# A change to a kernel

A Trainium2 kernel in raw Bass. Each change is traced through the code before it is run; then its result is given, and at the end why.

## The inputs

From the reference program:

~~~python
kernel_name = 'mk_seq_preln_d2_jaxref_r8_32ae03'
~~~

The reference program's inputs, by name, type and shape:

~~~text
L0_attn_x: float32 [8, 256, 256]
L0_attn_W: float32 [256, 256]
L0_attn_g1: float32 [16]
L0_attn_g2: float32 [16]
L0_attn_g3: float32 [16]
L0_ffn_gate_w: float32 [4, 256]
L0_ffn_w1: float32 [4, 512, 256]
L0_ffn_w3: float32 [4, 512, 256]
L0_ffn_w2: float32 [4, 256, 512]
L0_ffn_sw1: float32 [256, 256]
L0_ffn_sw3: float32 [256, 256]
L0_ffn_sw2: float32 [256, 256]
L1_attn_Wk: float32 [256, 256]
L1_attn_Wv: float32 [256, 256]
L1_attn_Wr: float32 [256, 256]
L1_attn_Wo: float32 [256, 256]
L1_attn_tm_k: float32 [1, 1, 256]
L1_attn_tm_v: float32 [1, 1, 256]
L1_attn_tm_r: float32 [1, 1, 256]
L1_attn_time_decay: float32 [256]
L1_attn_time_first: float32 [256]
L1_attn_ln_g: float32 [256]
L1_attn_ln_b: float32 [256]
L1_ffn_gate_w: float32 [8, 256]
L1_ffn_gate_b: float32 [8]
L1_ffn_w1: float32 [8, 512, 256]
L1_ffn_b1: float32 [8, 512]
L1_ffn_w2: float32 [8, 256, 256]
L1_ffn_b2: float32 [8, 256]
~~~

## The kernel

This version passes the check below. Parts that the changes do not touch are left out, as marked.

~~~python
from contextlib import ExitStack, contextmanager
import numpy as np
import concourse.bass as bass
from concourse import mybir
ALU = mybir.AluOpType
ACT = mybir.ActivationFunctionType
F32 = mybir.dt.float32
F32R = mybir.dt.float32r
AX_X = mybir.AxisListType.X
P = 128
B, T, D = 8, 256, 256
TOK = B * T
NT = TOK // P
KB = D // P
S = T // P
NH, DH = 16, 16
NP = NH // 2
LN_EPS = 1e-5
RMS_EPS = 1.1920928955078125e-07
def f32(ap):
    return ap.bitcast(F32)
def at_least(eng, semaphore, value):
    if not (isinstance(value, int) and value <= 0):
        eng.wait_ge(semaphore, value)
def upto(value, most):
    return min(value, most) if isinstance(value, int) else value
def split_product(pe, out, lhs, rhs, k_blocks):
    steps = [(a, c, k) for k in range(k_blocks) for a, c in ((0, 0), (0, 1), (1, 0))]
# ... lines 29 to 39 stand in the diff
    m = Names()
    sb = lambda name, shape, dt=F32: ctx.enter_context(nc.sbuf_tensor(name, shape, dt))
    m.x_res = sb("x_res", [P, NT, D])
    m.ident = sb("ident", [P, P])
    m.bn6 = sb("bn6", [P, NT, 6])
    m.mv = sb("mv", [P, NT, 2])
    m.var_eps = sb("var_eps", [P, NT])
    m.rstd = sb("rstd", [P, NT])
    m.neg_half = sb("neg_half", [P, 512])
    m.upper = sb("upper", [P, P])
    m.ones = sb("ones", [P, P])
    m.ones_r = sb("ones_r", [P, P], F32R)
    m.count_up = sb("count_up", [P, P])
    m.group_starts = sb("group_starts", [P, NT])
    m.token = sb("token", [P, 2 * NT])
    m.neg_row = sb("neg_row", [P, 1])
    m.expert_less = {tag: sb(f"expert_less_{tag}", [P, e]) for tag, e in (("f0", 4), ("f1", 8))}
    m.banks = ctx.enter_context(nc.psum_tensor("banks", [P, 8, 512], F32))
    return m
def attention_phase(nc, m, A, ctx):
    SMALL_BOUND = 60.0
    NQ, QH = 4, 4
    NB = QH * S
    SUMS_ON_DVE = NB - S
    I32 = mybir.dt.int32
    sb = lambda name, shape, dt=F32: ctx.enter_context(nc.sbuf_tensor(f"a_{name}", shape, dt))
    sem = lambda name: nc.alloc_semaphore(f"a_{name}")
    ints = {n: sb(f"int_{n}", [P, w], I32) for n, w in
            (("count_up", P), ("group_starts", NT), ("token", 2 * NT), ("neg_row", 1), ("f0", 4), ("f1", 8))}
    w_stage, wt = sb("w_stage", [P, KB, D]), sb("wt", [P, KB, D])
    w_g3 = sb("w_g3", [P, KB, D])
# ... lines 71 to 77 left out
    xn = sb("xn", [P, S, D])
# ... lines 79 to 87 left out
    ytmp, ytok = sb("ytmp", [P, S, QH, DH]), sb("ytok", [P, 2, S, D])
    yt = sb("yt", [P, KB, T])
    (x_rest, wt_here, g_here, w_here, id_zero, id_ready, half_ready, upper_ready, iota_done,
     prep, gq_ready, col_ready, xn_ready, xt_in, xt_ready, wt_in, wt_ready, ms_in, ms_ready, rr_found, rr_ready, rr_in,
     u_ready, v_in, v_ready, q_first, q_ready, s_ready, max_found, max_ready, exp_done, turned_in, turned_ready, sum_done, rs_done,
     vr_ready, av_done, outt_ready, yraw_in, ytmp_done, ytok_done, yt_in, yt_ready, proj_in, x1_done, bn_done, aggr_done,
     eps_done, rstd_done, row_done, mean_done, w_ready) = (
# ... lines 95 to 98 left out
        "vr_ready av_done outt_ready yraw_in ytmp_done ytok_done yt_in yt_ready proj_in x1_done bn_done aggr_done "
        "eps_done rstd_done row_done mean_done w_ready".split())
    x_first = [sem(f"x{b}_here") for b in range(2)]
    own, early = m.banks[:, 0, :], m.banks[:, 1, :]
    av = lambda n: m.banks[:, 2 + n % 2, 0:T]
    yraw = lambda n: m.banks[:, 2 + n % 2, T:2 * T]
    scores = m.banks[:, 4:8, :].rearrange("p i (s t) -> p i s t", s=S)
# ... lines 106 to 109 left out
    def schedule(w):
# ... lines 111 to 115 left out
        for b in range(1, 4):
            w.level(b)
# ... lines 118 to 126 left out
        for b in range(4, B):
            w.level(b)
# ... lines 129 to 142 left out
        for b in range(B):
            for p in range(NQ):
# ... lines 145 to 180 left out
                if p == 3:
                    if b > 0:
                        w.copy_y(b - 1)
                        w.project(b - 1)
# ... lines 185 to 189 left out
        last = NQ * B - 1
        for step in (w.take_out, w.rows, w.collect):
            step(last)
        for step in (w.turn_y, w.copy_y, w.project):
            step(B - 1)
# ... lines 195 to 205 left out
    class Work:
        def __init__(self, maxima):
            self.maxima = maxima
        def level(self, b): pass
# ... lines 210 to 234 left out
        def project(self, b): pass
        def add(self, b, s): pass
# ... lines 237 to 250 left out
    def _(pe):
        class PE(Work):
# ... lines 253 to 285 left out
            def turn_u(self, b):
                pe.wait_ge(u_ready, whole(b))
                for s in range(S):
                    for k in range(KB):
                        last = pe.transpose(own[:, s * D + k * P:s * D + (k + 1) * P],
                                            ut[:, b % 2, k, s * P:(s + 1) * P], m.ident[:])
                last.then_inc(v_in, 1)
            def score(self, n):
# ... lines 294 to 301 left out
                for s in range(S):
                    for i in range(QH):
                        rows = slice(32 * i, 32 * i + 32)
# ... lines 305 to 345 left out
            def project(self, b):
# ... lines 347 to 349 left out
                for s in range(S):
                    for k in range(KB):
                        last = pe.matmul(own[:, s * D:(s + 1) * D], yt[:, k, s * P:(s + 1) * P], w_g3[:, k, :],
# ... lines 353 to 359 left out
    def _(act):
        class Act(Work):
            def copy_x(self, b):
                act.wait_ge(xt_in, b + 1)
                at_least(act, wt_in, b)
                act.activation(xt[:].rearrange("p k t -> p (k t)"), early, ACT.Copy).then_inc(xt_ready, 1)
            def copy_w(self, b):
# ... lines 367 to 370 left out
                act.activation(wt_x[:, b % 2].rearrange("p k t -> p (k t)"), early, ACT.Copy).then_inc(wt_ready, 1)
            def make_q(self, b, half):
# ... lines 373 to 377 left out
                for e in range(2):
                    last = act.activation(qt[:, b % 2, e, half, :], ut[:, b % 2, half, :], ACT.Copy,
# ... lines 380 to 403 left out
            def turn_e(self, n):
                if self.maxima:
                    act.wait_ge(turned_in, n + 1)
                    at_least(act, av_done, n)
                    act.activation(turned[:], scores.rearrange("p i s t -> p (i s) t"), ACT.Copy).then_inc(turned_ready, 1)
            def take_out(self, n):
                act.wait_ge(av_done, n + 1)
                at_least(act, yraw_in, n - 1)
                act.activation(outt[:, n % 2, :], av(n), ACT.Copy).then_inc(outt_ready, 1)
            def copy_y(self, b):
                act.wait_ge(yt_in, b + 1)
                at_least(act, proj_in, b)
                act.activation(yt[:].rearrange("p k t -> p (k t)"), own, ACT.Copy).then_inc(yt_ready, 1)
# ... lines 417 to 419 left out
    def _(dve):
        class Dve(Work):
# ... lines 422 to 424 left out
            def level(self, b):
                if b < 2:
                    dve.wait_ge(x_first[b], 16)
                elif b == 2:
                    dve.wait_ge(x_rest, 16)
                self.aggregate(b)
            def aggregate(self, b):
                two = slice(S * b, S * b + S)
                for t in range(S * b, S * b + S):
                    last = dve.bn_stats(m.bn6[:, t, :], m.x_res[:, t, :])
                last.then_inc(bn_done, 1)
                self.counted += 1
                dve.wait_ge(bn_done, self.counted)
                for t in range(S * b, S * b + S):
                    last = dve.bn_aggr(m.mv[:, t, :], m.bn6[:, t, :])
                last.then_inc(aggr_done, 1)
                dve.wait_ge(aggr_done, self.counted)
                dve.tensor_scalar(m.var_eps[:, two], m.mv[:, two, 1], LN_EPS, None, ALU.add).then_inc(eps_done, 1)
            def stats(self, b):
                dve.wait_ge(x1_done, b + 1 if b + 1 < B else B - 1 + S)
                self.aggregate(b)
# ... lines 446 to 498 left out
            def ratio(self, n):
# ... lines 500 to 503 left out
                here = slice(NB * p, NB * p + NB)
# ... lines 505 to 526 left out
            def add(self, b, half):
                if half is None:
                    dve.wait_ge(proj_in, S * b + S)
                    two = m.x_res[:, S * b:S * b + S, :]
                    dve.tensor_tensor(two, two, own.rearrange("p (s c) -> p s c", s=S), ALU.add).then_inc(x1_done, 1)
                else:
                    dve.wait_ge(proj_in, S * b + S)
                    one = m.x_res[:, S * b + half, :]
                    dve.tensor_tensor(one, one, own[:, half * D:(half + 1) * D], ALU.add).then_inc(x1_done, 1)
# ... lines 536 to 544 left out
        dve.tensor_copy(m.ones_r[:], m.ones[:])
        start = Start()
        start.level(0)
# ... lines 548 to 556 left out
    def _(pool):
        class Pool(Work):
            def deviations(self, two):
                pool.tensor_tensor(m.rstd[:, two], m.var_eps[:, two], m.neg_half[:, two], ALU.pow).then_inc(rstd_done, 1)
            def norm(self, b):
                if b < 3:
                    pool.wait_ge(eps_done, b + 1)
                    self.deviations(slice(S * b, S * b + S))
                pool.wait_ge(rstd_done, min(b + 1, 4))
                at_least(pool, xt_in, b)
                for s in range(S):
                    t = S * b + s
                    last = pool.tensor_scalar(xn[:, s, :], m.x_res[:, t, :], m.mv[:, t, 0:1],
                                              m.rstd[:, t:t + 1], ALU.subtract, ALU.mult)
                last.then_inc(xn_ready, 1)
            def roots(self):
                pool.wait_ge(eps_done, B)
                self.deviations(slice(S * 3, NT))
            def stats(self, b):
                pool.wait_ge(eps_done, B + b + 1)
                self.deviations(slice(S * b, S * b + S))
            def root(self, b):
                pool.wait_ge(ms_ready, b + 1)
                for half in halves(b):
                    part = lambda tile: tile if half is None else tile.rearrange("p (s k h) -> p k s h", s=S, k=KB)[:, half]
                    pool.tensor_tensor(part(rr[:]), part(ms_eps[:]), part(m.neg_half[:, 0:S * NH]), ALU.pow).then_inc(rr_found, 1)
# ... lines 583 to 587 left out
                    else:
                        for s in range(S):
                            at = slice(s * NH + half * NH // KB, s * NH + (half + 1) * NH // KB)
# ... lines 591 to 602 left out
        pool.memset(m.neg_half[:], -0.5).then_inc(half_ready, 1)
# ... lines 604 to 626 left out
class Mixture:
    def __init__(self, tag, experts, hidden, gated, shared, slope, lin_bias):
# ... lines 629 to 633 left out
        self.hb = hidden // P
def mixture_memory(nc, v, ctx):
# ... lines 636 to 642 left out
    if v.lin_bias:
        k.b1, k.b2 = sb("b1", [P, v.experts, 2 * v.hidden]), sb("b2", [P, v.experts, D], F32R)
    k.xn_dram = nc.dram_tensor(f"{v.tag}_xn", [TOK + 1, D], F32).ap()
    k.y_dram = nc.dram_tensor(f"{v.tag}_y", [2 * TOK + v.tiles * P, D], F32).ap()
    return k
def mixture_weights(nc, v, k, ctx):
    sb = lambda name, shape: ctx.enter_context(nc.sbuf_tensor(f"{v.tag}_{name}", shape, F32R))
    k.w13 = [[sb(f"w13_{part}{kb}", [P, v.experts, 2 * v.hidden]) for kb in range(KB)] for part in ("hi", "lo")]
    k.w2 = [[sb(f"w2_{part}{hb}", [P, v.experts, D]) for hb in range(v.hb)] for part in ("hi", "lo")]
def router_phase(nc, m, A, v, k, ctx):
    E, HS = v.experts, 256
# ... lines 654 to 656 left out
    xn = sb("xn", [P, 2, S, D])
    xt = sb("xt", [P, 2, KB, S * P])
    gate = sb("gate", [P, KB, E])
    gate_b = sb("gate_b", [P, E])
    w_shapes = ((KB, 2 * v.hidden), (v.hb, D))
    w_kinds = ((0,), (1,)) if 2 * E == B else ((0, 1), (0, 1))
    stages = {(kind, z): sb(f"stage{kind}{z}", [P, *w_shapes[kind]]) for z in range(2) for kind in w_kinds[z]}
    if v.shared:
        s13, s2 = sb("s13", [P, KB, 2 * HS]), sb("s2", [P, HSB, D])
        th, s1, h = (sb(n, [P, 2, HSB * S * P]) for n in ("th", "s1", "h"))
    if v.lin_bias:
        bias_stage2 = sb("bias2", [2, E, D])
# ... lines 669 to 679 left out
    spare = sb("spare", [1, D])
    w_dram = (A["w13T"].rearrange("e (k p) n -> p e k n", p=P), A["w2T"].rearrange("e (k p) n -> p e k n", p=P))
    w_parts = (k.w13, k.w2)
# ... lines 683 to 716 left out
    def _(sp):
        sp.dma_start(gate[:], A["gateT"].rearrange("(k p) n -> p k n", p=P)).then_inc(small_here, 16)
        if v.lin_bias:
            sp.dma_start(gate_b[:], A["gate_b"].rearrange("(o d) -> o d", o=1).broadcast_to([P, E])).then_inc(small_here, 16)
            sp.dma_start(bias_stage2[:], A["b2"].rearrange("(o e) n -> o e n", o=1).broadcast_to([2, E, D])).then_inc(small_here, 16)
# ... lines 722 to 748 left out
    def _(pool):
        pool.memset(spare[:], 0.0).then_inc(spare_zero, 1)
        if v.lin_bias:
            pool.memset(f32(k.b2[:]), 0.0).then_inc(bias_zero, 1)
    @block.tensor
    def _(pe):
        class PE(Work):
            def turn(self, c, z):
                pe.wait_ge(xn_ready, c + 1)
                at_least(pe, xt_ready, c)
                for kb in range(KB):
                    for s in range(S):
                        last = pe.transpose(m.banks[:, 0, (kb * S + s) * P:(kb * S + s + 1) * P],
                                            xn[:, z, s, kb * P:(kb + 1) * P], m.ident[:])
                last.then_inc(xt_in_psum, 1)
            def products(self, c, z):
                pe.wait_ge(xt_ready, c + 1)
                at_least(pe, lg_done, c)
                for s in range(S):
                    for kb in range(KB):
                        last = pe.matmul(m.banks[:, 1, s * E:(s + 1) * E], xt[:, z, kb, s * P:(s + 1) * P], gate[:, kb, :],
                                         start=(kb == 0), stop=(kb == KB - 1))
                last.then_inc(lg_in_psum, 1)
                if v.shared:
                    at_least(pe, h_done, c - 1)
                    for j in range(2):
                        for hb in range(HSB):
                            col = j * HS + hb * P
                            for kb in range(KB):
                                last = pe.matmul(m.banks[:, 2 + 2 * z + j, hb * S * P:(hb + 1) * S * P], s13[:, kb, col:col + P],
                                                 xt[:, z, kb, :], start=(kb == 0), stop=(kb == KB - 1))
                    last.then_inc(up_done, 1)
            def down(self, c, z):
                pe.wait_ge(h_done, c + 1)
                at_least(pe, added, c)
                for s in range(S):
                    for hb in range(HSB):
                        last = pe.matmul(m.banks[:, 6 + z, s * D:(s + 1) * D],
                                         h[:, z, hb * S * P + s * P:hb * S * P + (s + 1) * P], s2[:, hb, :],
                                         start=(hb == 0), stop=(hb == HSB - 1))
# ... lines 789 to 794 left out
    def _(act):
        class Act(Work):
            def turn(self, c, z):
                act.wait_ge(xt_in_psum, c + 1)
                at_least(act, up_done, c - 1)
                act.activation(xt[:, z].rearrange("p k t -> p (k t)"), m.banks[:, 0, :], ACT.Copy).then_inc(xt_ready, 1)
            def products(self, c, z):
                if v.shared:
                    act.wait_ge(up_done, c + 1)
                    at_least(act, s1_done, c - 1)
                    act.activation(th[:, z], m.banks[:, 2 + 2 * z, :], ACT.Tanh, scale=v.slope / 2).then_inc(th_done, 1)
            def weights(self, c, z, half):
                for kind in w_kinds[z]:
                    act.wait_ge(stage_here[kind, z], 16 * (half + 1))
                    for row, part in enumerate(w_parts[kind][0]):
                        last = act.activation(part[:, expert_at(c, half), :], stages[kind, z][:, row:row + 1, :], ACT.Copy)
# ... lines 811 to 814 left out
    def _(dve):
        class Dve(Work):
            def norm(self, c, z, half):
# ... lines 818 to 820 left out
                for s in range(S):
                    at = bass.ds(S * c + s, 1)
                    last = dve.tensor_scalar(xn[:, z, s:s + 1, :], m.x_res[:, at, :], m.mv[:, at, 0],
                                             m.rstd[:, at], ALU.subtract, ALU.mult)
                last.then_inc(xn_ready, 1)
            def products(self, c, z):
                dve.wait_ge(lg_in_psum, c + 1)
                out = k.logits[:, :, bass.ds(S * c, S)]
                lg = m.banks[:, 1, 0:S * E].rearrange("p (s e) -> p e s", s=S)
# ... lines 830 to 834 left out
                if v.shared:
                    dve.wait_ge(th_done, c + 1)
                    at_least(dve, h_done, c - 1)
                    dve.scalar_tensor_tensor(out=s1[:, z], in0=th[:, z], scalar=1.0, in1=m.banks[:, 2 + 2 * z, :],
# ... lines 839 to 841 left out
                    dve.scalar_tensor_tensor(out=h[:, z], in0=s1[:, z], scalar=0.5, in1=m.banks[:, 3 + 2 * z, :],
                                             op0=ALU.mult, op1=ALU.mult).then_inc(h_done, 1)
            def down(self, c, z):
                dve.wait_ge(down_done, c + 1)
                two = m.x_res[:, bass.ds(S * c, S), :]
                dve.tensor_tensor(two, two, m.banks[:, 6 + z, :].rearrange("p (s c) -> p s c", s=S), ALU.add).then_inc(added, 1)
# ... lines 848 to 855 left out
        if v.lin_bias:
            flat = lambda t: t[0:2].rearrange("p e n -> p (e n)")
            dve.wait_ge(bias_zero, 1)
            dve.tensor_copy(k.b2[0:2], bias_stage2[:]).then_inc(bias_done, 1)
            dve.wait_ge(bias_done, 1)
            dve.scalar_tensor_tensor(out=flat(k.b2), in0=f32(flat(k.b2)), scalar=m.neg_row[0:2, 0:1], in1=flat(bias_stage2),
                                     op0=ALU.mult, op1=ALU.add).then_inc(bias_done, 1)
        schedule(dve, Dve())
def rank_phase(nc, m, v, k, ctx):
    E, NTL = v.experts, v.tiles
# ... lines 866 to 870 left out
    lg2, both, ex, diff, ex2 = (sb("lg2", [P, E, NT]), sb("both", [P, E, NT]), sb("ex", [P, E, NT]),
                                sb("diff", [P, NT]), sb("ex2", [P, NT]))
    total = sb("total", [P, NT])
    count, before, zeros = sb("count", [P, E, NT]), sb("before", [P, E, NT]), sb("zeros", [P, E * NT])
# ... lines 875 to 885 left out
    step, scalar_step, picks, ranked, rows_ready, listed, zeros_ready, tiles_known, first_plane = (
        sem(n) for n in "step scalar_step picks ranked rows_ready listed zeros_ready tiles_known first_plane".split())
# ... lines 888 to 895 left out
    def _(act):
# ... lines 897 to 900 left out
        act.activation(tile_tok[:, 0:NT, 1, :], tile_oh[:, 0:NT, :], ACT.Copy, scale=-1.0).then_inc(first_plane, 1)
    @block.tensor
    def _(pe):
        pe.wait_ge(ranked, 1)
        flat = both[:].rearrange("p e t -> p (e t)")
        pe.matmul(m.banks[:, 0, 0:E * NT], m.upper[:], flat, start=True, stop=True)
        pe.matmul(m.banks[:, 1, 0:E * NT], m.ones[:], flat, start=True, stop=True).then_inc(listed, 1)
        pe.wait_ge(rows_ready, 1)
        for j in range(2 * NT):
            last = pe.matmul(m.banks[:, 2, 0:NTL], row_oh[:, j, :], tile_tok[:, j, 0, :],
# ... lines 911 to 913 left out
        for j in range(NT):
            last = pe.matmul(m.banks[:, 3, 0:NTL], row_oh[:, j, :], tile_tok[:, j, 1, :],
# ... lines 916 to 918 left out
    def _(dve):
        done = [0]
        def then(ins):
            done[0] += 1
            ins.then_inc(step, 1)
            dve.wait_ge(step, done[0])
# ... lines 925 to 951 left out
        then(dve.tensor_copy(flat(count), m.banks[:, 1, 0:E * NT]))
# ... lines 953 to 961 left out
        then(dve.tensor_tensor(flat(rank), m.banks[:, 0, 0:E * NT], flat(before), ALU.add))
# ... lines 963 to 984 left out
        token, plane = m.banks[:, 2, 0:NTL], m.banks[:, 3, 0:NTL]
        then(dve.tensor_scalar(k.token_of[:], token, float(TOK), None, ALU.add))
        then(dve.scalar_tensor_tensor(out=unused[:], in0=token, scalar=0.0, in1=neg_spare[:],
                                      op0=ALU.is_equal, op1=ALU.mult))
        dve.wait_ge(listed, 3)
        then(dve.scalar_tensor_tensor(out=unused[:], in0=plane, scalar=float(TOK), in1=unused[:],
                                      op0=ALU.mult, op1=ALU.subtract))
        then(dve.scalar_tensor_tensor(out=k.slot_of[:], in0=unused[:], scalar=2.0 * TOK, in1=token,
                                      op0=ALU.add, op1=ALU.add))
def expert_phase(nc, m, v, k, ctx, block, A, r):
    HB, NTL, HID = v.hb, v.tiles, v.hidden
    GB, YB, SCATTER_LAG = 6, 8, 3
    sb = lambda name, shape, dt=F32: ctx.enter_context(nc.sbuf_tensor(f"{v.tag}x_{name}", shape, dt))
    sem = lambda name: nc.alloc_semaphore(f"{v.tag}x_{name}")
    xg = sb("xg", [P, GB, D])
    xt_hi, xt_lo = sb("xt_hi", [P, 2, KB * P], F32R), sb("xt_lo", [P, 2, KB * P], F32R)
    th, s1, h = (sb(n, [P, 2, HID]) for n in ("th", "s1", "h"))
    if v.lin_bias:
        hb1 = sb("hb1", [P, 2, 2 * HID])
    ht_hi, ht_lo = sb("ht_hi", [P, 2, HID], F32R), sb("ht_lo", [P, 2, HID], F32R)
    yout = sb("yout", [P, YB, D])
    (xt_in_psum, xth, xtl, up_done, hb1_done, th_done, s1_done, h_done, ht_in_psum, hth, htl, down_done, y_done) = (
        sem(n) for n in
        "xt_in_psum xth xtl up_done hb1_done th_done s1_done h_done ht_in_psum hth htl down_done y_done".split())
    up_read = hb1_done if v.lin_bias else h_done
    gathered = [sem(f"gathered{z}") for z in range(GB)]
    scattered = [sem(f"scattered{z}") for z in range(YB)]
    r_loaded, decay_grown, sign_done, r_edges = (sem(n) for n in "r_loaded decay_grown sign_done r_edges".split())
    PREPARE_FROM = 4
    U = 2 * HID // 512
    up_banks = lambda t: m.banks[:, U * (t % 2):U * (t % 2) + U, :].rearrange("p b n -> p (b n)")
    glu = lambda t: up_banks(t)[:, 0:HID]
# ... lines 1017 to 1023 stand in the diff
        w.pick(0)
        w.up(0)
        w.pick(1)
        w.turn_x(2)
        for t in range(NTL):
            if t + 1 < NTL:
                w.up(t + 1)
            if t + 2 < NTL:
                w.pick(t + 2)
            w.turn_h(t)
            if t + 3 < NTL:
                w.turn_x(t + 3)
            if t > 0:
                w.down(t - 1)
        w.down(NTL - 1)
    @block.gpsimd
    def _(pool):
        def gather(t):
            at_least(pool, xt_in_psum, t - GB + 1)
            pool.indirect_dma_start(xg[:, t % GB, :], None, k.xn_dram,
                                    bass.IndirectOffsetOnAxis(ap=k.token_of[:, t:t + 1], axis=0)).then_inc(gathered[t % GB], 16)
        for t in range(GB):
            gather(t)
        if r:
            pool.memset(r.cen_other[:], -1.0 / D)
            pool.memset(r.mean_of[:], 1.0 / D).then_inc(r_edges, 1)
            pool.wait_ge(r_edges, 1)
            pool.tensor_tensor(r.cen_same[:], m.ident[:], r.mean_of[:], ALU.subtract)
        for t in range(NTL + SCATTER_LAG):
            if t + GB < NTL:
                gather(t + GB)
            if t >= SCATTER_LAG:
                done = t - SCATTER_LAG
                pool.wait_ge(y_done, done + 1)
                pool.indirect_dma_start(k.y_dram, bass.IndirectOffsetOnAxis(ap=k.slot_of[:, done:done + 1], axis=0),
                                        yout[:, done % YB, :], None).then_inc(scattered[done % YB], 16)
        for z in range(YB):
            pool.wait_ge(scattered[z], 16 * ((NTL - z + YB - 1) // YB))
    if r:
        @block.sync
        def _(sp):
# ... lines 1065 to 1067 left out
            for t, n in ((r.decay, "time_decay"), (r.first, "time_first"), (r.gain, "ln_g"), (r.shift, "ln_b")):
# ... lines 1069 to 1073 left out
    def _(pe):
        class PE:
            expert = {}
            def turn_x(self, t):
                pe.wait_ge(gathered[t % GB], 16 * (t // GB + 1))
                at_least(pe, xtl, t - 1)
                for kb in range(KB):
                    last = pe.transpose(x_turned(t)[:, kb * P:(kb + 1) * P], xg[:, t % GB, kb * P:(kb + 1) * P], m.ident[:])
                last.then_inc(xt_in_psum, 1)
            def pick(self, t):
                self.expert[t] = pe.value_load(k.expert_of[0:1, t:t + 1], min_val=0, max_val=v.experts - 1)
            def up(self, t):
                e = bass.ds(self.expert[t], 1)
                pe.wait_ge(xth, t + 1)
                pe.wait_ge(xtl, t + 1)
                at_least(pe, up_read, t - 1)
                xt = (xt_hi, xt_lo)
                for u in range(U):
                    out, cols = up_banks(t)[:, u * 512:(u + 1) * 512], slice(u * 512, (u + 1) * 512)
                    steps = [(kb, c, a) for kb in range(KB) for c in range(2) for a in range(2 - c)]
                    for i, (kb, c, a) in enumerate(steps):
                        last = pe.matmul(out, xt[a][:, t % 2, kb * P:(kb + 1) * P], k.w13[c][kb][:, e, cols],
                                         start=(i == 0), stop=(i == len(steps) - 1))
                last.then_inc(up_done, 1)
            def turn_h(self, t):
                pe.wait_ge(h_done, t + 1)
                at_least(pe, htl, t)
                for hb in range(HB):
                    last = pe.transpose(h_turned[:, hb * P:(hb + 1) * P], h[:, t % 2, hb * P:(hb + 1) * P], m.ident[:])
                last.then_inc(ht_in_psum, 1)
            def down(self, t):
# ... lines 1105 to 1117 stand in the diff
    @block.scalar
    def _(act):
        class Act:
            def pick(self, t): pass
            def turn_x(self, t):
                act.wait_ge(xt_in_psum, t + 1)
                at_least(act, up_done, t - 1)
                act.activation(xt_hi[:, t % 2, :], x_turned(t), ACT.Copy).then_inc(xth, 1)
            def tanh(self, t):
                at_least(act, s1_done, t - 1)
                if v.lin_bias:
                    act.wait_ge(hb1_done, t + 1)
                    act.activation(th[:, t % 2, :], hb1[:, t % 2, 0:HID], ACT.Tanh, scale=v.slope / 2).then_inc(th_done, 1)
                else:
                    act.wait_ge(up_done, t + 1)
                    act.activation(th[:, t % 2, :], glu(t), ACT.Tanh, scale=v.slope / 2).then_inc(th_done, 1)
            def up(self, t):
                if t == 0 or not v.lin_bias:
                    self.tanh(t)
            def turn_h(self, t):
                act.wait_ge(ht_in_psum, t + 1)
                at_least(act, down_done, t - 1)
                act.activation(ht_hi[:, t % 2, :], h_turned, ACT.Copy, scale=0.5).then_inc(hth, 1)
                if v.lin_bias and t + 1 < NTL:
                    self.tanh(t + 1)
# ... lines 1143 to 1149 stand in the diff
        act.preload_act_table(ACT.Tanh)
        schedule(Act())
    @block.vector
    def _(dve):
        class Dve:
            def pick(self, t): pass
            def turn_x(self, t):
                dve.wait_ge(xth, t + 1)
                at_least(dve, up_done, t - 1)
                dve.tensor_tensor(xt_lo[:, t % 2, :], x_turned(t), f32(xt_hi[:, t % 2, :]), ALU.subtract).then_inc(xtl, 1)
            def gated(self, t):
                glu_part, lin_part = (hb1[:, t % 2, 0:HID], hb1[:, t % 2, HID:2 * HID]) if v.lin_bias else (glu(t), lin(t))
                dve.wait_ge(th_done, t + 1)
                at_least(dve, h_done, t - 1)
                dve.scalar_tensor_tensor(out=s1[:, t % 2, :], in0=th[:, t % 2, :], scalar=1.0, in1=glu_part, op0=ALU.add,
                                         op1=ALU.mult).then_inc(s1_done, 1)
                dve.wait_ge(s1_done, t + 1)
                at_least(dve, ht_in_psum, t - 1)
                dve.scalar_tensor_tensor(out=h[:, t % 2, :], in0=lin_part, scalar=float(v.lin_bias), in1=s1[:, t % 2, :],
                                         op0=ALU.add, op1=ALU.mult).then_inc(h_done, 1)
            def up(self, t):
                if v.lin_bias:
                    e = bass.ds(dve.value_load(k.expert_of[0:1, t:t + 1], min_val=0, max_val=v.experts - 1), 1)
                    dve.wait_ge(up_done, t + 1)
                    at_least(dve, h_done, t - 1)
                    dve.tensor_tensor(hb1[:, t % 2, :], up_banks(t), k.b1[:, e, :].rearrange("p e n -> p (e n)"),
                                      ALU.add).then_inc(hb1_done, 1)
                    if t == 0:
                        self.gated(t)
# ... lines 1179 to 1190 left out
            def prepare(self, n):
                if n == 0:
# ... lines 1193 to 1196 left out
                    dve.tensor_scalar(r.shift[:], r.shift[:], 0.5, None, ALU.mult).then_inc(sign_done, 1)
# ... lines 1198 to 1205 left out
                elif 3 * KB < n <= 4 * KB:
                    eb = n - 1 - 3 * KB
                    dve.tensor_scalar(r.wo_gain[:, eb, :], r.w_stage[:, 3, eb, :], r.gain[:, eb:eb + 1], None, ALU.mult)
                    dve.tensor_scalar(r.wo_shift[:, eb, :], r.w_stage[:, 3, eb, :], r.shift[:, eb:eb + 1], None, ALU.mult)
        schedule(Dve())
    k.y_done, k.scattered, k.scatters = y_done, scattered, [16 * ((NTL - z + YB - 1) // YB) for z in range(YB)]
def planes_phase(nc, m, v, k, out, ctx, block):
    sb = lambda name, shape, dt=F32: ctx.enter_context(nc.sbuf_tensor(f"{v.tag}c_{name}", shape, dt))
    sem = lambda name: nc.alloc_semaphore(f"{v.tag}c_{name}")
    y = sb("y", [P, 2, NT, D])
# ... lines 1216 to 1247 left out
def rwkv_memory(nc, ctx):
# ... lines 1249 to 1251 left out
    r.w_stage, r.w_mixed = sb("w_stage", [P, 4, KB, D]), sb("w_mixed", [P, 3, 2, KB, D])
    r.wo_gain, r.wo_shift = sb("wo_gain", [P, EB, D]), sb("wo_shift", [P, EB, D])
    r.tm, r.tm_less = sb("tm", [P, 3, KB]), sb("tm_less", [P, 3, KB])
    r.decay, r.first, r.gain, r.shift = (sb(n, [P, EB]) for n in ("decay", "first", "gain", "shift"))
# ... lines 1256 to 1258 left out
def rwkv_phase(nc, m, r, k, ctx, block):
# ... lines 1260 to 1263 left out
    y = sb("y", [P, 2, NT, D])
    ve_in, less_mean, neg_mean = sb("ve_in", [P, NT]), sb("less_mean", [P, NT]), sb("neg_mean", [P, NT])
    xn = sb("xn", [P, S, D])
# ... lines 1267 to 1273 left out
    ve, rstd = sb("ve", [P, S]), sb("rstd", [P, S])
    names = ("edges first_weighed second_weighed first_added added stats_done mv_done ve_in_done root_done neg_mean_ready "
# ... lines 1276 to 1278 left out
             "out_done x_done bn_done aggr_done eps_done next_rstd")
    done = {n: sem(n) for n in names.split()}
# ... lines 1281 to 1283 left out
    bank = lambda n: m.banks[:, n, :]
    def schedule(w):
# ... lines 1286 to 1303 left out
        for b in range(B):
            if b + 1 < B:
                front(b + 1)
            if b > 0:
                w.centre(b - 1)
            w.scores(b)
            if b > 0:
                w.square(b - 1)
            w.grow(b)
            if b + 2 < B:
                w.root(b + 2)
            w.gap(b)
            if b > 0:
                w.gate(b - 1)
                w.shift(b - 1)
            w.clamp(b)
            if b > 0:
                w.add_shift(b - 1)
                w.project(b - 1)
                w.deviate(b - 1)
            if b + 2 < B:
                w.norm(b + 2)
            if b + 3 < B:
                w.weigh(b + 3)
            if b + 1 < B:
                w.products(b + 1)
            w.scan(b)
            if b > 0:
                w.vary(b - 1)
# ... lines 1333 to 1344 stand in the diff
        def stats(self, b): pass
        def root(self, b): pass
        def norm(self, b): pass
        def turn(self, b): pass
        def take_x(self, b): pass
        def products(self, b): pass
        def scores(self, b): pass
        def grow(self, b): pass
        def gap(self, b): pass
        def clamp(self, b): pass
        def scan(self, b): pass
        def divide(self, b): pass
        def centre(self, b): pass
        def square(self, b): pass
        def gate(self, b): pass
        def shift(self, b): pass
        def add_shift(self, b): pass
        def project(self, b): pass
# ... lines 1363 to 1368 stand in the diff
            sp.wait_ge(semaphore, value)
        for b in range(B):
            for c in range(2):
                plane = k.y_dram[c * TOK + S * P * b:c * TOK + S * P * (b + 1)]
                sp.dma_start(y[:, c, S * b:S * b + S, :], plane.rearrange("(s p) d -> p s d", p=P)).then_inc(here[c][b], 16)
    @block.tensor
    def _(pe):
        class PE(Work):
            def turn(self, b):
                pe.wait_ge(done["xn_ready"], b + 1)
                at_least(pe, done["xt_ready"], b)
                for kb in range(KB):
                    for s in range(S):
                        last = pe.transpose(bank(0)[:, (kb * S + s) * P:(kb * S + s + 1) * P],
                                            xn[:, s, kb * P:(kb + 1) * P], m.ident[:])
                last.then_inc(done["xt_in_psum"], 1)
            def products(self, b):
                pe.wait_ge(done["xt_ready"], b + 1)
                for kind, free, made in ((2, "th_done", "r_done"), (0, "ku_ready", "k_done"), (1, "v_ready", "v_done")):
                    at_least(pe, done[free], b)
                    for eb in range(EB):
                        for j in range(2 * KB):
                            last = pe.matmul(bank(1 + kind)[:, eb * T:(eb + 1) * T],
                                             r.w_mixed[:, kind, j // KB, j % KB, eb * P:(eb + 1) * P],
                                             xt[:, b % 2, j % KB, 1 - j // KB:T + 1 - j // KB],
                                             start=(j == 0), stop=(j == 2 * KB - 1))
                    last.then_inc(done[made], 1)
            def centre(self, b):
                pe.wait_ge(done["wkv_done"], b + 1)
# ... lines 1398 to 1404 left out
            def shift(self, b):
                pe.wait_ge(done["s1_done"], b + 1)
                at_least(pe, done["shift_added"], b)
                for s in range(S):
                    for eb in range(EB):
                        last = pe.matmul(bank(7)[:, s * D:(s + 1) * D], s1[:, b % 2, eb, s * P:(s + 1) * P],
                                         r.wo_shift[:, eb, :], start=(eb == 0), stop=(eb == EB - 1))
                last.then_inc(done["shifted"], 1)
            def project(self, b):
                pe.wait_ge(done["rw_done"], b + 1)
                at_least(pe, done["x_done"], b)
                for s in range(S):
                    for eb in range(EB):
                        last = pe.matmul(bank(6)[:, s * D:(s + 1) * D], rw[:, eb, s * P:(s + 1) * P],
                                         r.wo_gain[:, eb, :], start=(eb == 0), stop=(eb == EB - 1))
                last.then_inc(done["out_done"], 1)
            def deviate(self, b):
# ... lines 1422 to 1431 left out
    def _(act):
        class Act(Work):
            def weigh(self, b):
                for c, made in ((0, "first_weighed"), (1, "second_weighed")):
                    act.wait_ge(here[c][b], 16)
                    for t in range(S * b, S * b + S):
                        last = act.activation(y[:, c, t, :], y[:, c, t, :], ACT.Copy, scale=k.weight[:, c, t:t + 1])
                    last.then_inc(done[made], 1)
            def norm(self, b):
                act.wait_ge(done["neg_mean_ready"], b + 1)
                at_least(act, done["xt_in_psum"], b)
                for s in range(S):
                    t = S * b + s
                    last = act.activation(xn[:, s, :], m.x_res[:, t, :], ACT.Identity, bias=neg_mean[:, t:t + 1],
                                          scale=m.rstd[:, t:t + 1])
                last.then_inc(done["xn_ready"], 1)
            def take_x(self, b):
                act.wait_ge(done["xt_in_psum"], b + 1)
                at_least(act, done["v_done"], b - 1)
                act.activation(xt[:, b % 2, :, 1:T + 1], bank(0).rearrange("p (k t) -> p k t", k=KB),
                               ACT.Copy).then_inc(done["xt_ready"], 1)
            def products(self, b):
# ... lines 1454 to 1459 left out
                act.activation(flat(s1[:, b % 2]), flat(th[:]), ACT.Copy, bias=1.0).then_inc(done["s1_done"], 1)
                act.wait_ge(done["k_done"], b + 1)
                at_least(act, done["less_done"], b)
                act.activation(k_in, bank(1).rearrange("p (e t) -> p e t", e=EB), ACT.Copy).then_inc(done["k_ready"], 1)
# ... lines 1464 to 1469 left out
                act.activation(flat(vs[:]), bank(2), ACT.Copy).then_inc(done["v_ready"], 1)
            def square(self, b):
# ... lines 1472 to 1489 left out
    def _(dve):
        class Dve(Work):
            def stats(self, b):
                two = slice(S * b, S * b + S)
                dve.wait_ge(done["added"], b + 1)
                for t in range(S * b, S * b + S):
                    last = dve.bn_stats(m.bn6[:, t, :], m.x_res[:, t, :])
                last.then_inc(done["stats_done"], 1)
                dve.wait_ge(done["stats_done"], b + 1)
                for t in range(S * b, S * b + S):
                    last = dve.bn_aggr(m.mv[:, t, :], m.bn6[:, t, :])
                last.then_inc(done["mv_done"], 1)
                dve.wait_ge(done["mv_done"], b + 1)
                dve.tensor_scalar(less_mean[:, two], m.mv[:, two, 0], -1.0, None, ALU.mult)
                dve.tensor_scalar(ve_in[:, two], m.mv[:, two, 1], LN_EPS, None, ALU.add).then_inc(done["ve_in_done"], 1)
# ... lines 1505 to 1531 left out
                then(dve.tensor_tensor(den[:], ex[:, 0], ab[:, 1, :, 0:T], ALU.mult), "e1b_done")
                then(dve.tensor_tensor(den[:], den[:], ex[:, 1], ALU.add), "den_done")
                then(dve.reciprocal(rden[:], den[:]), "rden_done")
                dve.wait_ge(done["num_done"], b + 1)
                at_least(dve, done["centred"], b)
                dve.tensor_tensor(wkv[:], num[:], rden[:], ALU.mult).then_inc(done["wkv_done"], 1)
            def gate(self, b):
                dve.wait_ge(done["centred"], b + 1)
                dve.wait_ge(done["sq_done"], b + 1)
                dve.wait_ge(done["s1_done"], b + 1)
                at_least(dve, done["out_done"], b)
                dve.tensor_tensor(flat(rw[:]), bank(4), flat(s1[:, b % 2]), ALU.mult).then_inc(done["rw_done"], 1)
            def add_shift(self, b):
                dve.wait_ge(done["shifted"], b + 1)
                two = m.x_res[:, S * b:S * b + S, :]
                dve.tensor_tensor(two, two, bank(7).rearrange("p (s c) -> p s c", s=S), ALU.add).then_inc(done["shift_added"], 1)
            def vary(self, b):
                dve.wait_ge(done["var_done"], b + 1)
                at_least(dve, done["rstd_done"], b)
                dve.tensor_scalar(ve[:], bank(5)[:, 0:S], LN_EPS, None, ALU.add).then_inc(done["ve_done"], 1)
            def add(self, b):
                dve.wait_ge(done["out_done"], b + 1)
                dve.wait_ge(done["rstd_done"], b + 1)
                dve.wait_ge(done["shift_added"], b + 1)
                for s in range(S):
                    x_t = m.x_res[:, S * b + s, :]
                    last = dve.scalar_tensor_tensor(out=x_t, in0=bank(6)[:, s * D:(s + 1) * D], scalar=rstd[:, s:s + 1],
                                                    in1=x_t, op0=ALU.mult, op1=ALU.add)
                last.then_inc(done["x_done"], 1)
                dve.wait_ge(done["x_done"], b + 1)
# ... lines 1562 to 1571 stand in the diff
            def gather_up(self, b):
                two = m.x_res[:, S * b:S * b + S, :]
                pool.wait_ge(done["first_weighed"], b + 1)
                pool.tensor_tensor(two, two, y[:, 0, S * b:S * b + S, :], ALU.add).then_inc(done["first_added"], 1)
# ... lines 1576 to 1581 stand in the diff
                pool.tensor_tensor(m.rstd[:, two], ve_in[:, two], m.neg_half[:, 0:S], ALU.pow).then_inc(done["root_done"], 1)
                pool.wait_ge(done["root_done"], b + 1)
                pool.tensor_tensor(neg_mean[:, two], less_mean[:, two], m.rstd[:, two], ALU.mult).then_inc(done["neg_mean_ready"], 1)
            def grow(self, b):
                pool.wait_ge(done["sc_done"], b + 1)
                pool.wait_ge(done["v_ready"], b + 1)
                at_least(pool, done["scan_done"], b)
                pool.tensor_tensor(sc[:, 0], sc[:, 1], vs[:], ALU.mult).then_inc(done["f2v_done"], 1)
            def clamp(self, b):
                pool.wait_ge(done["ex_done"], b + 1)
                pool.tensor_tensor(e2v[:], ex[:, 1], vs[:], ALU.mult).then_inc(done["e2v_done"], 1)
            def vary(self, b):
                pool.wait_ge(done["ve_done"], b + 1)
                at_least(pool, done["x_done"], b)
                pool.tensor_tensor(rstd[:], ve[:], m.neg_half[:, 0:S], ALU.pow).then_inc(done["rstd_done"], 1)
            def divide(self, b):
                pool.wait_ge(done["den_done"], b + 1)
                pool.tensor_tensor(e1a[:], ex[:, 0], ab[:, 0, :, 0:T], ALU.mult).then_inc(done["e1a_done"], 1)
                pool.wait_ge(done["e1a_done"], b + 1)
# ... lines 1601 to 1612 stand in the diff
        with phase(nc) as scope:
            attention_phase(nc, m, A, scope)
        with ExitStack() as both:
            r = rwkv_memory(nc, both)
            mixture_layer(nc, m, {name[3:]: ap for name, ap in A.items() if name.startswith("f0_")},
                          Mixture("f0", 4, 512, "all", True, 1.0, 0), A, r)
        mixture_layer(nc, m, {name[3:]: ap for name, ap in A.items() if name.startswith("f1_")},
                      Mixture("f1", 8, 256, "two", False, 1.702, 1), A, None, out)
@contextmanager
def phase(nc):
    before = nc.snapshot_sems()
    with ExitStack() as scope:
        yield scope
    nc.clear_and_free_semaphores(nc.allocated_since(before))
    nc.all_engine_barrier()
def mixture_layer(nc, m, A, v, all_inputs, r, out=None):
    with ExitStack() as layer:
        k = mixture_memory(nc, v, layer)
        with phase(nc) as scope:
            with ExitStack() as weights:
                mixture_weights(nc, v, k, weights)
                with phase(nc) as inner:
                    router_phase(nc, m, A, v, k, inner)
                with phase(nc) as inner:
                    rank_phase(nc, m, v, k, inner)
                block = scope.enter_context(nc.Block())
                with ExitStack() as buffers:
                    expert_phase(nc, m, v, k, buffers, block, all_inputs, r)
                    if not r:
# ... lines 1642 to 1644 left out
def laid_out(inputs):
# ... lines 1646 to 1648 left out
    a = {
        "L0_attn_x": i["L0_attn_x"].reshape(TOK, D),
# ... lines 1651 to 1664 left out
    for n in ("tm_k", "tm_v", "tm_r", "time_decay", "time_first", "ln_g", "ln_b"):
        a[n] = i[f"L1_attn_{n}"].reshape(D)
    return {name: np.ascontiguousarray(v) for name, v in a.items()}
def kernel(**inputs):
# ... lines 1669 to 1674 left out
    out = nc.dram_tensor("out_x", (TOK, D), F32, kind="ExternalOutput").ap()
    build_program(nc, A, out)
    result = run_bass_kernel_spmd(nc, [arrays], core_ids=[0])
    return result.results[0]["out_x"].reshape(B, T, D)
~~~

## The check

Each version is built for the chip and then run in the instruction-level simulator with its race detector on. The run must end, and the outputs must be finite and agree with the reference within bounds. A version can fail by a data race, a semaphore race, a deadlock, NaN or inf, wrong values, a read of memory that it has not written, or a refusal by the build. The simulator fills memory that was never written with NaN and refuses most reads of bytes that still belong to an earlier tile.

## Change 1, to the kernel above

~~~diff
--- before.py
+++ after.py
@@ -29,11 +29,6 @@
     for n, (a, c, k) in enumerate(steps):
         last = pe.matmul(out, lhs(a, k), rhs(c, k), start=(n == 0), stop=(n == len(steps) - 1))
     return last
-def aggregate(dve, m, aggr_done):
-    for t in range(NT):
-        last = dve.bn_aggr(m.mv[:, t, :], m.bn6[:, t, :])
-    last.then_inc(aggr_done, 1)
-    dve.wait_ge(aggr_done, 1)
 class Names:
     pass
 def shared_memory(nc, ctx):
@@ -1017,7 +1012,8 @@
     lin = lambda t: up_banks(t)[:, HID:2 * HID]
     x_turned = lambda t: m.banks[:, 4 + t % 2, 0:D]
     h_turned = m.banks[:, 6, 0:HID]
-    y_psum = m.banks[:, 7, 0:D]
+    y_banks = (7, 3) if U == 1 else (7,)
+    y_psum = lambda t: m.banks[:, y_banks[t % len(y_banks)], 0:D]
     def schedule(w):
         w.turn_x(0)
         w.turn_x(1)
@@ -1105,13 +1101,13 @@
                 e = bass.ds(self.expert.pop(t), 1)
                 pe.wait_ge(hth, t + 1)
                 pe.wait_ge(htl, t + 1)
-                at_least(pe, y_done, t)
+                at_least(pe, y_done, t + 1 - len(y_banks))
                 ht = (ht_hi, ht_lo)
                 if v.lin_bias:
-                    pe.matmul(y_psum, m.ones_r[:], k.b2[:, e, :], start=True, stop=False)
+                    pe.matmul(y_psum(t), m.ones_r[:], k.b2[:, e, :], start=True, stop=False)
                 steps = [(hb, c, a) for hb in range(HB) for c in range(2) for a in range(2 - c)]
                 for i, (hb, c, a) in enumerate(steps):
-                    last = pe.matmul(y_psum, ht[a][:, t % 2, hb * P:(hb + 1) * P], k.w2[c][hb][:, e, :],
+                    last = pe.matmul(y_psum(t), ht[a][:, t % 2, hb * P:(hb + 1) * P], k.w2[c][hb][:, e, :],
                                      start=(i == 0 and not v.lin_bias), stop=(i == len(steps) - 1))
                 last.then_inc(down_done, 1)
         schedule(PE())
@@ -1143,7 +1139,7 @@
             def down(self, t):
                 act.wait_ge(down_done, t + 1)
                 at_least(act, scattered[t % YB], 16 * (t // YB))
-                act.activation(yout[:, t % YB, :], y_psum, ACT.Copy).then_inc(y_done, 1)
+                act.activation(yout[:, t % YB, :], y_psum(t), ACT.Copy).then_inc(y_done, 1)
                 if r and t == PREPARE_FROM - 1:
                     act.wait_ge(r_loaded, 16 * 11)
                     act.activation(r.grown[:], r.decay[:], ACT.Exp).then_inc(decay_grown, 1)
@@ -1333,12 +1329,17 @@
             w.divide(b)
             if b + 3 < B:
                 w.gather_up(b + 3)
+            if b > 1:
+                w.level(b - 2)
             if b > 0:
                 w.add(b - 1)
             if b + 3 < B:
                 w.stats(b + 3)
-        for step in (w.centre, w.square, w.gate, w.shift, w.add_shift, w.project, w.deviate, w.vary, w.add):
+        for step in (w.centre, w.square, w.gate, w.shift, w.add_shift, w.project, w.deviate, w.vary):
             step(B - 1)
+        w.level(B - 2)
+        w.add(B - 1)
+        w.level(B - 1)
     class Work:
         def weigh(self, b): pass
         def gather_up(self, b): pass
@@ -1363,6 +1364,7 @@
         def deviate(self, b): pass
         def vary(self, b): pass
         def add(self, b): pass
+        def level(self, b): pass
     @block.sync
     def _(sp):
         for semaphore, value in zip(k.scattered, k.scatters):
@@ -1562,10 +1564,15 @@
                 for t in range(S * b, S * b + S):
                     last = dve.bn_stats(m.bn6[:, t, :], m.x_res[:, t, :])
                 last.then_inc(done["bn_done"], 1)
+            def level(self, b):
+                two = slice(S * b, S * b + S)
+                dve.wait_ge(done["bn_done"], b + 1)
+                for t in range(S * b, S * b + S):
+                    last = dve.bn_aggr(m.mv[:, t, :], m.bn6[:, t, :])
+                last.then_inc(done["aggr_done"], 1)
+                dve.wait_ge(done["aggr_done"], b + 1)
+                dve.tensor_scalar(m.var_eps[:, two], m.mv[:, two, 1], LN_EPS, None, ALU.add).then_inc(done["eps_done"], 1)
         schedule(Dve())
-        dve.wait_ge(done["bn_done"], B)
-        aggregate(dve, m, done["aggr_done"])
-        dve.tensor_scalar(m.var_eps[:], m.mv[:, :, 1], LN_EPS, None, ALU.add).then_inc(done["eps_done"], 1)
     @block.gpsimd
     def _(pool):
         class Pool(Work):
@@ -1576,6 +1583,8 @@
                 pool.wait_ge(done["first_added"], b + 1)
                 pool.wait_ge(done["second_weighed"], b + 1)
                 pool.tensor_tensor(two, two, y[:, 1, S * b:S * b + S, :], ALU.add).then_inc(done["added"], 1)
+                if b == 2:
+                    pool.drain()
             def root(self, b):
                 two = slice(S * b, S * b + S)
                 pool.wait_ge(done["ve_in_done"], b + 1)
@@ -1601,12 +1610,14 @@
                 pool.wait_ge(done["e2v_done"], b + 1)
                 at_least(pool, done["wkv_done"], b)
                 pool.tensor_tensor(num[:], e1a[:], e2v[:], ALU.add).then_inc(done["num_done"], 1)
+            def level(self, b):
+                two = slice(S * b, S * b + S)
+                pool.wait_ge(done["eps_done"], b + 1)
+                pool.tensor_tensor(m.rstd[:, two], m.var_eps[:, two], m.neg_half[:, 0:S], ALU.pow).then_inc(done["next_rstd"], 1)
         pool.memset(xt[:, :, :, 0], 0.0)
         pool.memset(top[:, :, 0], NEVER)
         pool.memset(ab[:, :, :, 0], 0.0).then_inc(done["edges"], 1)
         schedule(Pool())
-        pool.wait_ge(done["eps_done"], 1)
-        pool.tensor_tensor(m.rstd[:], m.var_eps[:], m.neg_half[:, 0:NT], ALU.pow).then_inc(done["next_rstd"], 1)
 def build_program(nc, A, out):
     with ExitStack() as ctx:
         m = shared_memory(nc, ctx)
~~~

### Trace

1. The hunks, in order.
 - Module function `aggregate` is deleted.
 - `y_psum` becomes a function of t over `y_banks`: (7, 3) when U == 1, else (7,).
 - PE `down` waits `y_done` for `t + 1 - len(y_banks)` and writes `y_psum(t)`.
 - Act `down` reads `y_psum(t)`.
 - The rwkv schedule gains `level(b - 2)`, and its tail becomes level(B-2), add(B-1), level(B-1).
 - `Work` gains an empty `level`.
 - Dve `level` does bn_aggr and var_eps per b (`aggr_done`, `eps_done`); the whole-tensor ending goes.
 - Pool `gather_up` drains at b == 2.
 - Pool `level` writes `m.rstd` two columns at a time (`next_rstd`); the final pow goes.

2. Is the deleted name still called? The one printed call of the bare name, `aggregate(dve, m, done["aggr_done"])`, goes in the same diff. Attention calls `self.aggregate(b)`, a method. Unprinted lines cannot be checked. Attention has its own counted `aggr_done`, so it has no visible use for the deleted form.

3. Which layer takes two y banks? `U = 2 * HID // 512`. f0 has hidden 512, so U = 2, up banks are 0..3 and `y_banks` is (7,). The wait is `t + 1 - 1 = t`, as before. f1 has hidden 256, so U = 1, up banks are `m.banks[:, t % 2]`, that is 0 and 1. `x_turned` takes 4 and 5, `h_turned` 6, y takes 7 and 3. Bank 3 has no other printed user in the f1 expert phase. Rank's `plane` and the router's banks use bank 3 in earlier `phase` scopes, each ended by `nc.all_engine_barrier()`. The body of planes_phase is largely left out.

4. Does the loosened wait protect bank reuse? f1 by hand:
 - t = 0: wait value -1, skipped; bank 7.
 - t = 1: value 0, skipped; bank 3.
 - t = 2: `y_done` >= 1, so Act has read tile 0 from bank 7.
 - t = 3: >= 2, tile 1 read from bank 3.
 - t = NTL-1: >= NTL-2, so tile NTL-3, the last holder of that bank, is read.
 Act increments `y_done` on the activation that reads, so completion is signalled. PE writing 7 while Act reads 3 touches different banks, which the Trainium skill's PSUM page says run clean.

5. Is accumulation in bank 3 begun correctly? f1 has `lin_bias` 1, so the first matmul is `pe.matmul(y_psum(t), m.ones_r[:], ..., start=True, stop=False)`, followed by start=False products. Every group is finished in program order on PE before the next opens, and each has a bank to itself. Stale bits are cleared by that first matmul. The width is 256 fp32, or 1024 bytes, inside one bank.

6. Does PE running one tile ahead break other buffers? `ht_hi[:, t % 2]` is rewritten under `at_least(act, down_done, t - 1)`, keyed on PE's reads, not on `y_done`. `down_done` is incremented only by PE, so a higher value still means tile t has finished when Act passes `down_done >= t + 1`. `yout` keeps its `scattered` guard. Pool's `y_done >= done + 1` still counts Act's increments in order.

7. Coverage of `level`. In the loop, `b > 1` gives level(0) at b = 2 through level(5) at b = 7. The tail gives 6 and 7. All eight pairs of 16 columns are covered once. `level(b - 2)` stands before `add(b - 1)`; add(b - 2) ran in trip b - 1. At b = 2, level(0) waits `bn_done >= 1`, met by add(0) in trip 1. At the tail, level(6) waits 7, after add(6) in trip 7; level(7) waits 8, after add(7). The removed wait `bn_done >= B` survives as the last level's wait.

8. Dve `level` internals. bn_aggr reads `bn6` behind the `bn_done` wait. The var_eps op reads `mv` behind `aggr_done >= b + 1`. These close the same-engine read-after-write that DRAIN does not close. Overwriting `mv[:, t]`: its printed rwkv readers are the two tensor_scalars of `stats(b)` on DVE. The later one raises `ve_in_done`, which Pool's root waits on, and the chain root, norm, turn, products, x_done(b) precedes level(b).

9. Does Pool's early write of `m.rstd[:, two]` race Act's norm, which reads it as `scale`? For b = 0, Act norm(0) raises `xn_ready` on its last activation. PE turn waits on it, then `xt_in_psum`, `xt_ready`, products, and the scan, gate and project path to `out_done(0)`. DVE add(0) waits `out_done`, and its `bn_done`, then `aggr_done`, then `eps_done` order Pool's level(0) behind the read. norm(b) only touches columns of its own b, so norm(4) running near level(0) uses other bytes. `neg_mean` on Pool reads `m.rstd` before raising `neg_mean_ready`, on which norm depends, so it is covered too.

10. Can the new Pool wait form a cycle? In trip b, Pool does divide(b), gather_up(b+3), level(b-2), then waits `eps_done >= b - 1`. DVE's level(b-2) follows its divide(b), whose need `num_done` comes from Pool's divide(b), already issued. Level itself needs only DVE's own earlier semaphores. DVE's next waits, `rstd_done` in add(b-1) and `added` in stats(b+3), come from Pool's vary(b-1) and gather_up(b+3), both ahead of Pool's level. At the tail, Pool's vary(7) precedes its level(6), and DVE's vary(7) precedes DVE's level(6); add(7) gets `rstd_done` 8. No cycle is found.

11. Semaphore counts. `eps_done` rises once per level; Pool waits b + 1 in order, one incrementer. `aggr_done` likewise. `next_rstd` now ends at 8 rather than 1, and no printed line waits on it; it is cleared at the phase end.

12. `pool.drain()` at b == 2 follows the increment-bearing add. It waits for Pool to go idle and touches no memory or semaphore. Earlier Pool work needs nothing issued after it on Pool, so it cannot block for ever. The skill names drain as an instruction that waits for the engine to go fully idle.

13. Operands. The pow takes [P, 2] from `m.rstd`, `m.var_eps` and `m.neg_half[:, 0:S]`, all SBUF, as GpSimd needs. `neg_half` is set by `pool.memset` in attention. PE and Act inherit the empty `level`. No SBUF is added.

14. Weighing. The riskiest new access is Pool rewriting `m.rstd` while the batch loop runs; `pool.wait_ge(done["eps_done"], b + 1)` closes it through the x_done chain. The second is bank 3, closed by the `y_done` wait of `t - 1`. The unprinted planes_phase is the remaining doubt. The forecast is a pass.

Verdict before the run: it passes the check (chance of passing: 88 in 100).

### Result

The version passed the check. It also gave the right result on a Trainium2 chip.

## Why change 1 passed

A near version failed with a data race:

~~~text
PsumBankConflict: PSUM bank conflict (core 0): PE WRITE(banks) and the earlier Activation READ(banks) both use PSUM bank 7, partitions 0-31, and nothing orders them: the earlier instruction is Activation instruction #218 and engine PE is only synchronized with Activation instructions through #216.
Prior Instruction I-10047 : ACT Activation wait:S[f0x_down_done]>=1 out=[dt.float32@f0x_yout_set:[[2048, 128], [1, 256]]] in=[dt.float32@banks_set+3584:[[4096, 128], [1, 256]], 0, 1, 0] func=ActivationFunctionType.Copy  update:S[f0x_y_done]++1
[cut]
~~~

From that version to this one:

~~~diff
--- before.py
+++ after.py
@@ -1013,5 +1013,6 @@
     x_turned = lambda t: m.banks[:, 4 + t % 2, 0:D]
     h_turned = m.banks[:, 6, 0:HID]
-    y_psum = lambda t: m.banks[:, 7, t % 2 * D:t % 2 * D + D]
+    y_banks = (7, 3) if U == 1 else (7,)
+    y_psum = lambda t: m.banks[:, y_banks[t % len(y_banks)], 0:D]
     def schedule(w):
         w.turn_x(0)
@@ -1101,5 +1102,5 @@
                 pe.wait_ge(hth, t + 1)
                 pe.wait_ge(htl, t + 1)
-                at_least(pe, y_done, t - 1)
+                at_least(pe, y_done, t + 1 - len(y_banks))
                 ht = (ht_hi, ht_lo)
                 if v.lin_bias:
~~~

The weakest place is reuse of the y bank: PE may write the next tile while Act still reads the last. `y_banks = (7, 3) if U == 1 else (7,)` and `at_least(pe, y_done, t + 1 - len(y_banks))` keep it right together. In f0, U is 2 and bank 7 serves alone, so tile 1 needs `y_done` >= 1. In f1, U is 1; tile 1 goes to bank 3, and tile 2 returns to bank 7 after `y_done` >= 1.

The near version gave alternate tiles two halves of bank 7 (`t % 2 * D`) and waited only for `t - 1`. For tile 1 that is 0, so `at_least` emits no wait. The message shows the effect: Act's `f0x_down_done` >= 1 read starts at +3584, which is 7 × 512, tile 0's half. A PE write of the same bank is unordered with it. The part of the message shown does not name the PE instruction; it is likely tile 1's first matmul. Different columns do not help: the rule, in the message and on the skill's PSUM page, goes by bank and 32-partition quadrant.

`m.rstd` is safe because each `level(b)` follows `add(b)` through `bn_done` and `eps_done`, and Pool writes only that b's two columns.

The trace in hindsight. The forecast was right. Steps 3 and 4 decided it: U is 2 for f0 and 1 for f1, and the waits of t and t - 1 match one and two banks. The result settles the doubt over the unprinted planes_phase for this check, and the possible other user of bank 3. Step 9's path from products to gate, step 10's lack of a cycle, and step 2's unseen callers rested partly on left-out lines; the pass bears them out. Step 4 took separate banks, not separate columns, as what permits overlap, which is the point the near version failed on.

To carry over. When a PSUM output is double-buffered and its reuse wait is loosened by one tile, check that the two buffers lie in different banks for every layer's shape; disjoint columns of one bank still conflict.
